# A change to a kernel

A Trainium2 kernel in raw Bass. Each change is traced through the code before it is run; then its result is given, and at the end why.

## The inputs

The reference program's inputs, by name, type and shape:

~~~text
x: float32 [6250, 128]
src: int32 [100000]
dst: int32 [100000]
edge_attr_64: float32 [100000, 64]
edge_type_64: int32 [100000]
edge_weight: float32 [100000]
node_vec: float32 [6250]
L0_gnn_W_node: float32 [128, 128]
L0_gnn_b_node: float32 [128]
L0_gnn_W_edge: float32 [64, 128]
L0_gnn_b_edge: float32 [128]
L0_gnn_lyr_We: float32 [2, 128, 128]
L0_gnn_lyr_be: float32 [2, 128]
L0_gnn_lyr_W: float32 [2, 128, 128]
L0_gnn_att_src: float32 [2, 128]
L0_gnn_att_dst: float32 [2, 128]
L0_gnn_lyr_bias: float32 [2, 128]
L1_gnn_W: float32 [128, 128]
L1_gnn_b: float32 [128]
L2_gnn_rel_table: float32 [64, 128]
L2_gnn_Wq: float32 [128, 128]
L2_gnn_bq: float32 [128]
L2_gnn_Wk: float32 [128, 128]
L2_gnn_bk: float32 [128]
L2_gnn_Wv: float32 [128, 128]
L2_gnn_bv: float32 [128]
L2_gnn_W1: float32 [257, 128]
L2_gnn_b1: float32 [128]
L2_gnn_W2: float32 [128, 1]
L2_gnn_b2: float32 [1]
L2_gnn_time_coeff: float32 []
L3_gnn_W_in: float32 [128, 128]
L3_gnn_b_in: float32 [128]
L3_gnn_W_msg: float32 [128, 128]
L3_gnn_W_ih: float32 [384, 128]
L3_gnn_b_ih: float32 [384]
L3_gnn_W_hh: float32 [384, 128]
L3_gnn_b_hh: float32 [384]
L3_gnn_W_out: float32 [128, 128]
L3_gnn_b_out: float32 [128]
~~~

## The kernel

This version passes the check below. Parts that the changes do not touch are left out, as marked.

~~~python
from contextlib import ExitStack, contextmanager
import numpy as np
import concourse.bass as bass
from concourse import mybir
F32 = mybir.dt.float32
I32 = mybir.dt.int32
BF16 = mybir.dt.bfloat16
ALU = mybir.AluOpType
ACT = mybir.ActivationFunctionType
AX = mybir.AxisListType.X
P = 128
N = 6250
E = 100000
D = 128
BLOCKS = -(-N // P)
QUADS = -(-BLOCKS // 4)
NBP = QUADS * 4
NPAD = NBP * P
GT = 4
GE = GT * P
GROUPS = -(-E // GE)
HALF_G = GROUPS // 2
TILES = GROUPS * GT
V = GROUPS + BLOCKS - 1
VC = -(-V // P)
# ... lines 26 to 35 left out
HEADS = 8
HD = D // HEADS
# ... lines 38 to 40 left out
        self.sem, self.n = sem, 0
# ... lines 42 to 45 left out
def build(nc, A, out):
    top = ExitStack()
    with top:
        def sb(stack, name, shape, dt=F32):
            return stack.enter_context(nc.sbuf_tensor(name, shape, dt))
        def ps(stack, name, shape, dt=F32):
            return stack.enter_context(nc.psum_tensor(name, shape, dt))
        used = []
        def sem(stack, name):
            s = stack.enter_context(nc.semaphore(name))
            used.append(s)
            return s
        @contextmanager
        def phase():
            with ExitStack() as st:
                used.clear()
                yield st
                with nc.Block() as block:
                    @block.gpsimd
                    def _(pool):
                        for s in used:
                            pool.sem_clear(s)
        ident = sb(top, "ident", [P, P])
        iota = sb(top, "iota", [P, P])
        x_n = sb(top, "x_n", [P, NBP * D])
        acc = sb(top, "acc", [P, NBP * D])
        tmp = sb(top, "tmp", [P, NBP * D])
# ... lines 73 to 90 left out
        gat_tab = [nc.dram_tensor(f"gat_tab{l}", (NPAD, D), F32).ap() for l in range(2)]
# ... lines 92 to 103 left out
            lo = sb(st, "lo", [HALF_G, 2, 2 * GE], BF16)
# ... lines 105 to 118 left out
            er = sb(st, "er", [P, VC, 4, GE], I32)
# ... lines 120 to 125 left out
            mult = sb(st, "mult", [P, GROUPS // SLOTS])
# ... lines 127 to 303 left out
        w_node = load("node", [P, D], A["L0_gnn_W_node"])
        b_node = load("b_node", [P, 1], col(A["L0_gnn_b_node"]))
        w_lyr = load("lyr", [P, 2, D], A["L0_gnn_lyr_W"].rearrange("l k f -> k l f"))
        att = load("att", [P, 2, 2], None)
        b_lyr = [load(f"b_lyr{l}", [P, D], rep(A["L0_gnn_lyr_bias"][l, :])) for l in range(2)]
# ... lines 309 to 318 left out
        b_k = load("bk", [P, D], rep(A["L2_gnn_bk"]))
# ... lines 320 to 330 left out
        b_out = load("b_out", [P, D], rep(A["L3_gnn_b_out"]))
# ... lines 332 to 345 left out
        w_gat = sb(top, "w_gat", [P, 2, D + 2])
# ... lines 347 to 349 left out
        w_ihT = sb(top, "w_ihT", [P, 3, D])
        w_hhT = sb(top, "w_hhT", [P, 3, D])
        w_outT = sb(top, "w_outT", [P, D])
        half_rz = sb(top, "half_rz", [P, 2])
# ... lines 354 to 358 left out
        with phase() as st:
# ... lines 360 to 375 left out
            with nc.Block() as block:
                @block.sync
                def _(sp):
                    with nc.allow_non_contiguous_dma(reason="small bias columns"):
                        for dst, s in loads:
                            sp.dma_start(dst[tuple(slice(None) for _ in dst.shape)], s).then_inc(s_ld, 16)
                        sp.wait_ge(s_nv, 1)
                        sp.dma_start(nv[:, 0:BLOCKS - 1], A["node_vec"][0:(BLOCKS - 1) * P].rearrange("(b p) -> p b", p=P)).then_inc(s_ld, 16)
                        sp.dma_start(nv[0:N - (BLOCKS - 1) * P, BLOCKS - 1:BLOCKS],
                                     col(A["node_vec"][(BLOCKS - 1) * P:N])).then_inc(s_ld, 16)
                    sp.wait_ge(s_ld, NL + 32)
                @block.tensor
                def _(pe):
                    pe.wait_ge(s_ld, NL + 32)
                    n = 0
                    for n, (s, _) in enumerate(trans):
# ... lines 392 to 394 left out
                        nc.tensor.transpose(ps_t[n % 2][0:m, 0:k], s, ident[0:k, 0:k]).then_inc(s_wt, 1)
# ... lines 396 to 403 left out
                def _(dve):
# ... lines 405 to 417 left out
                    for l in range(2):
                        dve.wait_ge(s_wt, n + 1)
                        v.tensor_copy(w_gat[:, l, 0:D], w_lyr[:, l, :])
                        v.tensor_copy(w_gat[:, l, D:D + 2], ps_t[n % 2][:, 0:2]).then_inc(s_wc, 1)
# ... lines 422 to 435 left out
                    link(v.tensor_tensor(rel_r1[:, :], relR[:, :], rel_hi[:, :], ALU.subtract))
                    link(v.tensor_copy(rel_hm[:, :], rel_r1[:, :]))
                    link(v.tensor_tensor(relR[:, :], rel_r1[:, :], rel_hm[:, :], ALU.subtract))
                    link(v.tensor_copy(rel_lo[:, :], relR[:, :]))
                    link(v.tensor_copy(rel_hm[0:TYPES, :], rel_hi[0:TYPES, :]))
        def quad(t, q, width=D):
            return t[:, bass.ds(q * (4 * width), 4 * width)]
        def table_rows(tab, q):
            return tab[bass.ds(q * (4 * P), 4 * P), :].rearrange("(j p) c -> p j c", p=P)
        def wide(ap, n):
            return ap.unsqueeze(2).to_broadcast([P, ap.shape[1], n])
        gat = ExitStack()
        COLS = 3
        gx = sb(gat, "gx", [P, COLS, TILES])
        zx = sb(gat, "zx", [P, NBP * COLS])
        scol = sb(gat, "scol", [P, NBP])
        dcol = sb(gat, "dcol", [P, NBP])
# ... lines 453 to 533 stand in the diff
                pool.sem_inc(s_turn, 1)
                for t in range(GT):
                    pool.indirect_dma_start(rows[:, k, t, :], None, tab[:, :],
                                            bass.IndirectOffsetOnAxis(ap=src_slot[:, k, t:t + 1], axis=0)).then_inc(s_row[k], 16)
            for k in range(SLOTS):
                gather(0, k)
            with pool.Fori(1, GROUPS // SLOTS) as i:
                for k in range(SLOTS):
                    n = pool.value_load(done_row[0:1, bass.ds(i * SLOTS + (k - SLOTS), 1)], min_val=1, max_val=V)
                    pool.wait_ge(s_used, n + RING)
                    gather(i, k)
        def announce(sp, s_idx, s_row, s_landed):
            def indices(g, k):
                sp.dma_start(src_slot[:, k, :], src_g[:, bass.ds(g * GT, GT)]).then_inc(s_idx[k], 16)
            def arrived(r, k):
                sp.wait_ge(s_row[k], r * (16 * GT) + 16 * GT)
                sp.sem_inc(s_landed, 1)
# ... lines 551 to 553 left out
            with sp.Fori(0, rounds - 1) as i:
# ... lines 555 to 563 left out
        def landed(name):
            return [top.enter_context(nc.semaphore(f"{name}_landed{k}")) for k in range(SLOTS)]
        s_turn = sem(top, "gather_turn")
        def steps(first, body):
            whole = (V - 1) // RING
# ... lines 569 to 573 left out
        def gat_logits(l):
            with phase() as st:
# ... lines 576 to 586 left out
                ps_c = [ps(st, f"g{l}_psc{i}", [P, 2 * GT, 64]) for i in range(2)]
# ... lines 588 to 593 left out
                s_c = sem(st, f"g{l}_candidates")
# ... lines 595 to 597 left out
                with nc.Block() as block:
                    @block.gpsimd
                    def _(pool):
# ... lines 601 to 604 left out
                        pool.sem_inc(s_oh, RING)
                        with pool.Fori(0, GROUPS // RING) as i:
                            for k in range(RING):
                                g = i * RING + k
                                pool.wait_ge(s_c, g + 1)
# ... lines 610 to 627 left out
                    def _(sp):
                        with sp.Fori(0, GROUPS // RING) as i:
                            for k in range(RING):
                                g = i * RING + k
                                sp.wait_ge(s_oh, g + 1)
                                sp.wait_ge(s_oh2, g + 1)
                                sp.dma_start(trow[:, k, :], lo_rows[bass.ds(g, 1), :].to_broadcast([P, 2 * GE])).then_inc(s_lo[k], 16)
                    @block.vector
                    def _(dve):
# ... lines 637 to 663 left out
                        whole = (GROUPS - 1) // RING
# ... lines 665 to 691 left out
        def segment_softmax(name, x, heads, last_max=None):
            CH = {1: 112, HEADS: 16}[heads]
            J = TILES // CH
            R = heads * CH
            W = J * P
            with phase() as st:
                if heads == 1:
                    xs = sb(st, name + "_x", [R, W])[:, :]
                    new = sb(st, name + "_new", [R, W])[:, :]
                else:
                    xs = tmp[0:R, 0:W]
# ... lines 703 to 711 left out
                has = edge[:, 1, :]
                give = edge[:, 0, :]
# ... lines 714 to 722 left out
                s_e = sem(st, name + "_edges")
                s_g = sem(st, name + "_given")
# ... lines 725 to 728 left out
                s_c = sem(st, name + "_chain")
                xj = x[:, :, :].rearrange("p h (c j) -> p (h c) j", j=J)
                parts = [(j, min(4, J - j)) for j in range(0, J, 4)]
                with nc.Block() as block:
                    @block.sync
                    def _(sp):
                        def load(t, o):
                            for h in range(heads):
                                sp.dma_start(t[h * CH:(h + 1) * CH, :],
                                             dst_flat[o:o + TILES * P].rearrange("(c i) -> c i", c=CH)).then_inc(s_d, 16)
                        load(da, 1)
                        load(db, 0)
                        sp.wait_ge(s_db, 1)
                        load(new.bitcast(I32), 2)
                        sp.wait_ge(s_d, 3 * 16 * heads)
# ... lines 744 to 768 left out
                    def _(act):
                        for n, (j, m) in enumerate(parts):
                            act.wait_ge(s_x, n + 1)
                            nc.scalar.activation(xs[:, j * P:(j + m) * P], ps_x[n % 2][0:R, 0:m * P], ACT.Copy).then_inc(s_xc, 1)
                        act.wait_ge(s_oc, len(parts))
                        nc.scalar.activation(x[:, :, :], x[:, :, :], ACT.Exp).then_inc(s_xc, 1)
                        act.wait_ge(s_xc, len(parts) + 1)
                    @block.vector
                    def _(dve):
# ... lines 778 to 791 left out
                        for way in range(2):
# ... lines 793 to 812 left out
                            g3 = give.rearrange("o (h c) -> o h c", c=CH)
# ... lines 814 to 839 left out
        def edge_sums(name, x, heads, cols, zacc, tab, finish=None):
            with phase() as st:
# ... lines 842 to 849 left out
                s_e = sem(st, name + "_finish_exp")
# ... lines 851 to 858 left out
                AHEAD = 2
# ... lines 860 to 871 left out
                with nc.Block() as block:
                    @block.gpsimd
                    def _(pool):
                        if tab is not None:
                            gather_rows(pool, vr, tab, s_idx, s_val, s_wv)
                        else:
                            pool.wait_ge(s_z, 1)
                            with pool.Fori(0, V // RING) as i:
                                for k in range(RING):
                                    back(pool, nc.gpsimd, i * RING + k, k)
                            pool.wait_ge(s_acc, V + RING)
                    @block.sync
                    def _(sp):
                        if tab is not None:
                            announce(sp, s_idx, s_val, s_landed)
                            return
                        with sp.Fori(0, V // RING) as i:
                            for k in range(RING):
                                g = group_of(sp, i * RING + k)
                                sp.wait_ge(s_wv, i * RING + k + 1)
                                sp.dma_start(vr[:, k, :, :], edge_v[bass.ds(g * P, P), :].rearrange("p (t d) -> p t d", d=D)).then_inc(s_val[k], 16)
                    @block.vector
                    def _(dve):
# ... lines 895 to 914 left out
                        whole = (V - AHEAD) // RING
# ... lines 916 to 929 left out
                    def _(act):
# ... lines 931 to 937 left out
                        def take(v, k):
                            if tab is None:
                                act.wait_ge(s_acc, v + 1)
                                act.wait_ge(s_o, v + 1 + RING)
                                nc.scalar.activation(so[:, k, :], ps_o[k][:, 0:D + cols], ACT.Copy).then_inc(s_take, 1)
# ... lines 943 to 970 left out
        def gat_sums(l):
            es = sb(gat, f"f{l}_self", [P, NBP])
            has = sb(gat, f"f{l}_has", [P, NBP])
# ... lines 974 to 976 left out
            def finish(dve, act, s_ch, s_e):
# ... lines 978 to 980 left out
                if dve is None:
                    for t in (of_sum, of_self):
                        act.wait_ge(s_ch, F_EXP)
                        nc.scalar.activation(t[:, :], t[:, :], ACT.Exp).then_inc(s_e, 1)
# ... lines 985 to 987 left out
                def link(ins):
                    dve.wait_ge(s_ch, c.inc(ins))
# ... lines 990 to 1000 left out
                dve.wait_ge(s_e, 2)
# ... lines 1002 to 1010 left out
        def residual_norm(name, prep):
            with phase() as st:
# ... lines 1013 to 1015 left out
                s_ch = sem(st, f"{name}_chain")
# ... lines 1017 to 1019 left out
                x3 = x_n[:, :].rearrange("p (b d) -> p b d", d=D)
                with nc.Block() as block:
                    @block.vector
                    def _(dve):
                        v = nc.vector
                        c = Count(s_ch)
                        def link(ins):
                            dve.wait_ge(s_ch, c.inc(ins))
                        prep(link, st, t3, x3)
                        link(v.tensor_reduce(mean[:, :], t3, AX, ALU.add))
                        link(v.tensor_scalar(mean[:, :], mean[:, :], 1.0 / D, None, ALU.mult))
                        link(v.tensor_tensor(t3, t3, wide(mean[:, :], D), ALU.subtract))
                        link(v.tensor_tensor(x3, t3, t3, ALU.mult))
                        v.tensor_reduce(var[:, :], x3, AX, ALU.add).then_inc(s_var, 1)
                        dve.wait_ge(s_sd, 1)
                        link(v.reciprocal(sd[:, :], sd[:, :]))
                        link(v.tensor_tensor(x3, t3, wide(sd[:, :], D), ALU.mult))
                    @block.scalar
                    def _(act):
                        act.wait_ge(s_var, 1)
                        nc.scalar.activation(sd[:, :], var[:, :], ACT.Sqrt, bias=eps_c[:, :], scale=1.0 / D).then_inc(s_sd, 1)
        def every(b):
            return b[:, :].unsqueeze(1).to_broadcast([P, NBP, D])
        def gat_out(link, st, t3, x3):
            v = nc.vector
            a3 = acc[:, :].rearrange("p (b d) -> p b d", d=D)
            link(v.tensor_tensor(t3, t3, wide(of_self[:, :], D), ALU.mult))
            link(v.tensor_tensor(a3, a3, wide(of_sum[:, :], D), ALU.mult))
# ... lines 1048 to 1063 stand in the diff
                s_h = sem(st, f"{name}_h_done")
                s_hT = sem(st, f"{name}_hT_ready")
                s_g = sem(st, f"{name}_products_done")
                s_gsb = sem(st, f"{name}_rows_ready")
# ... lines 1068 to 1125 stand in the diff
                oh = sb(st, f"{name}_oh", [P, 2, GT, P])
                ps_o = [ps(st, f"{name}_pso{i}", [P, 512]) for i in range(2)]
                s_idx = [sem(st, f"{name}_idx{k}") for k in range(SLOTS)]
                s_row = landed(name)
                s_landed = sem(st, f"{name}_groups_landed")
                s_oh = sem(st, f"{name}_onehot_ready")
                s_o = sem(st, f"{name}_sums_done")
                s_acc = sem(st, f"{name}_sums_added")
                with nc.Block() as block:
                    @block.gpsimd
                    def _(pool):
                        pool.sem_inc(s_o, RING)
                        gather_rows(pool, rows, tab, s_idx, s_row, s_o)
                    @block.sync
                    def _(sp):
                        announce(sp, s_idx, s_row, s_landed)
                    @block.vector
                    def _(dve):
                        v_ = nc.vector
                        def front(v, k):
                            for t in range(GT):
                                col_ = bass.ds(v * GT + t, 1)
# ... lines 1148 to 1160 left out
                        def body(v, k):
                            front(v + 1, k + 1)
                            back(v, k)
# ... lines 1164 to 1167 left out
                    def _(pe):
                        pe.sem_inc(s_acc, 2)
                        with pe.Fori(0, V // RING) as i:
                            for k in range(RING):
# ... lines 1172 to 1177 left out
                                for t in range(GT):
                                    m = nc.tensor.matmul(ps_o[k % 2][:, 0:D], oh[:, k % 2, t, :], rows[:, bass.ds(slot, 1), t, :].rearrange("p o d -> p (o d)"),
                                                         start=(t == 0), stop=(t == GT - 1))
                                m.then_inc(s_o, 1)
        def gcn_start(eng, v, s_pre, s_act):
            if v is None:
                eng.wait_ge(s_pre, 1)
# ... lines 1185 to 1187 left out
            v.tensor_scalar(deg[:, :], deg[:, :], 0.0, None, ALU.is_gt).then_inc(s_pre, 1)
            eng.wait_ge(s_pre, 2)
            eng.wait_ge(s_act, 1)
            v.reciprocal(dis[:, :], dis[:, :]).then_inc(s_pre, 1)
            eng.wait_ge(s_pre, 3)
            v.tensor_tensor(dis[:, :], dis[:, :], deg[:, :], ALU.mult).then_inc(s_pre, 1)
            eng.wait_ge(s_pre, 4)
# ... lines 1195 to 1201 stand in the diff
            link(v.tensor_tensor(t3, t3, every(b_gcn), ALU.add))
            link(v.tensor_tensor(t3, t3, x3, ALU.add))
        def ggn_start(eng, v, s_pre, s_act):
# ... lines 1205 to 1227 stand in the diff
                s_c = sem(st, "gru_out_done")
                s_ac = sem(st, "gru_out_taken")
                s_ch = sem(st, "gru_chain")
                NCH = 5
                with nc.Block() as block:
# ... lines 1233 to 1284 stand in the diff
            if v is not None:
                v.memset(zrel[:, :], 0.0)
        def rel_give(dve, v, q, ps_c, xs, gsb, scr, s_ch):
# ... lines 1288 to 1303 stand in the diff
            with phase() as st:
                rows = sb(st, "s_rows", [P, RING, GT, 2 * D])
                qrows = sb(st, "s_qrows", [P, RING, GT, QW])
                dst_slot = sb(st, "s_dst_slot", [P, RING, GT], I32)
                trow = sb(st, "s_trow", [P, RING, GE], BF16)
                tid_i = sb(st, "s_tid_i", [P, 1], I32)
# ... lines 1310 to 1323 left out
                sc = sb(st, "s_sc", [P, GT, HEADS])
# ... lines 1325 to 1338 left out
                s_g = sem(st, "s_gate_tanh")
# ... lines 1340 to 1347 left out
                s_out = [sem(st, f"s_values_stored{k}") for k in range(RING)]
                s_ch = sem(st, "s_chain_logits")
# ... lines 1350 to 1356 left out
                def rounds(eng, body):
                    whole = (GROUPS - RING) // RING
# ... lines 1359 to 1363 left out
                with nc.Block() as block:
                    @block.gpsimd
                    def _(pool):
                        pool.sem_inc(s_sc, RING)
                        nc.gpsimd.iota(tid_i[:, :], pattern=[[0, 1]], base=0, channel_multiplier=1).then_inc(s_tid, 1)
                        with pool.Fori(0, GROUPS // RING) as i:
                            for k in range(RING):
# ... lines 1371 to 1373 left out
                                pool.sem_inc(s_turn, 1)
                                for t in range(GT):
                                    pool.indirect_dma_start(qrows[:, k, t, :], None, q_tab[:, :],
                                                            bass.IndirectOffsetOnAxis(ap=dst_slot[:, k, t:t + 1], axis=0)).then_inc(s_row[k], 16)
                                    pool.indirect_dma_start(rows[:, k, t, :], None, rel_tab[:, :],
                                                            bass.IndirectOffsetOnAxis(ap=src_slot[:, k, t:t + 1], axis=0)).then_inc(s_row[k], 16)
                    @block.sync
                    def _(sp):
# ... lines 1382 to 1388 left out
                        def body(i, k, has):
                            g, _, _ = at(i, k, 0)
                            if has(LEAD):
                                types(i, k, LEAD)
                            if not isinstance(i, int) or i > 0:
                                sp.wait_ge(s_out[k], i * 16)
                                sp.sem_inc(s_vfree, 1)
                            sp.wait_ge(s_row[k], i * FILL + FILL)
                            if has(RING):
                                indices(g + RING, k)
# ... lines 1399 to 1405 left out
                        whole = (GROUPS - RING) // RING
# ... lines 1407 to 1414 left out
                    def _(dve):
# ... lines 1416 to 1462 left out
                        def body(i, k, has):
                            if has(2):
                                early(i, k, 2)
                            if has(1):
                                logits(i, k, 1)
                            scores(i, k)
                            if has(1):
                                messages(i, k, 1)
# ... lines 1471 to 1486 left out
                    def _(pe):
# ... lines 1488 to 1497 left out
                        def turn(i, k, d):
                            g, s, _ = at(i, k, d)
                            pe.wait_ge(s_msg, g + 3)
                            for t in range(GT):
                                n = nc.tensor.transpose(ps_t[:, T[t]], msg[:, t, :], ident[:, :])
                            n.then_inc(s_mt, 1)
# ... lines 1504 to 1514 left out
                        def body(i, k, has):
                            keys(i, k)
                            if has(2):
                                relations(i, k, 2)
                            if has(1):
                                turn(i, k, 1)
# ... lines 1521 to 1527 left out
                    def _(act):
# ... lines 1529 to 1548 left out
                        def body(i, k, has):
                            if has(2):
                                time(i, k, 2)
                            if has(1):
                                gate(i, k, 1)
                            values(i, k)
                            if has(1):
                                turned(i, k, 1)
# ... lines 1557 to 1562 left out
        def rel_out(link, st, t3, x3):
            v = nc.vector
            rz = sb(st, "ro_rz", [P, NBP * HEADS])
            has = sb(st, "ro_has", [P, NBP * HEADS])
# ... lines 1567 to 1607 left out
            def _(sp):
                sp.dma_start(out[0:(BLOCKS - 1) * P, :].rearrange("(b p) d -> p b d", p=P), x_n[:, 0:(BLOCKS - 1) * D].rearrange("p (b d) -> p b d", d=D)).then_inc(s, 16)
                sp.dma_start(out[(BLOCKS - 1) * P:N, :], x_n[0:N - (BLOCKS - 1) * P, (BLOCKS - 1) * D:BLOCKS * D]).then_inc(s, 16)
                sp.wait_ge(s, 32)
# ... lines 1612 to 1631 left out
~~~

## The check

Each version is built for the chip and then run in the instruction-level simulator with its race detector on. The run must end, and the outputs must be finite and agree with the reference within bounds. A version can fail by a data race, a semaphore race, a deadlock, NaN or inf, wrong values, a read of memory that it has not written, or a refusal by the build. The simulator fills memory that was never written with NaN and refuses most reads of bytes that still belong to an earlier tile.

## Change 1, to the kernel above

~~~diff
--- before.py
+++ after.py
@@ -453,81 +453,23 @@
         of_sum = sb(gat, "of_sum", [P, NBP])
         of_self = sb(gat, "of_self", [P, NBP])
         def gat_nodes(l):
-            with phase() as st:
-                xs = sb(st, f"n{l}_xs", [P, 4 * D])
-                xT = sb(st, f"n{l}_xT", [P, 4 * P])
-                hT = sb(st, f"n{l}_hT", [P, 4 * P])
-                gsb = sb(st, f"n{l}_gsb", [P, 4, D])
-                gs = sb(st, f"n{l}_gs", [P, 4, D])
-                ps_a = ps(st, f"n{l}_psa", [P, 4 * P])
-                ps_b = ps(st, f"n{l}_psb", [P, 4 * P])
-                ps_c = ps(st, f"n{l}_psc", [P, 4, 256])
-                s_xs = sem(st, f"n{l}_xs_ready")
-                s_tr = sem(st, f"n{l}_transposed")
-                s_xT = sem(st, f"n{l}_xT_ready")
-                s_h = sem(st, f"n{l}_h_done")
-                s_hT = sem(st, f"n{l}_hT_ready")
-                s_g = sem(st, f"n{l}_g_done")
-                s_gsb = sem(st, f"n{l}_gsb_ready")
-                s_out = sem(st, f"n{l}_stored")
-                s_free = sem(st, f"n{l}_store_buffer_free")
-                s_ch = sem(st, f"n{l}_chain")
-                with nc.Block() as block:
-                    @block.vector
-                    def _(dve):
-                        v = nc.vector
-                        with dve.Fori(0, QUADS) as q:
-                            if l == 0:
-                                v.tensor_copy(xs[:, :], quad(x_n, q)).then_inc(s_xs, 1)
-                            else:
-                                g3 = quad(tmp, q).rearrange("p (j d) -> p j d", d=D)
-                                a3 = quad(acc, q).rearrange("p (j d) -> p j d", d=D)
-                                x3 = xs[:, :].rearrange("p (j d) -> p j d", d=D)
-                                v.tensor_tensor(x3, a3, wide(of_sum[:, bass.ds(q * 4, 4)], D), ALU.mult)
-                                v.tensor_tensor(gs[:, :, :], g3, wide(of_self[:, bass.ds(q * 4, 4)], D), ALU.mult).then_inc(s_ch, 1)
-                                dve.wait_ge(s_ch, q * 2 + 1)
-                                v.tensor_tensor(x3, x3, gs[:, :, :], ALU.add).then_inc(s_ch, 1)
-                                dve.wait_ge(s_ch, q * 2 + 2)
-                                v.tensor_tensor(x3, x3, b_lyr[0][:, :].unsqueeze(1).to_broadcast([P, 4, D]), ALU.add).then_inc(s_xs, 1)
-                            dve.wait_ge(s_tr, q + 1)
-                            v.tensor_copy(xT[:, :], ps_a[:, :]).then_inc(s_xT, 1)
-                            dve.wait_ge(s_g, q + 1)
-                            dve.wait_ge(s_free, q + 1)
-                            v.tensor_copy(gsb[:, :, :], ps_c[:, :, 0:D])
-                            v.tensor_copy(quad(tmp, q).rearrange("p (j d) -> p j d", d=D), ps_c[:, :, 0:D])
-                            v.tensor_copy(scol[:, bass.ds(q * 4, 4)].unsqueeze(2), ps_c[:, :, D:D + 1])
-                            v.tensor_copy(dcol[:, bass.ds(q * 4, 4)].unsqueeze(2), ps_c[:, :, D + 1:D + 2]).then_inc(s_gsb, 1)
-                        dve.wait_ge(s_gsb, QUADS)
-                    @block.tensor
-                    def _(pe):
-                        with pe.Fori(0, QUADS) as q:
-                            pe.wait_ge(s_xs, q + 1)
-                            for j in range(4):
-                                i = nc.tensor.transpose(ps_a[:, j * P:(j + 1) * P], xs[:, j * D:(j + 1) * D], ident[:, :])
-                            i.then_inc(s_tr, 1)
-                            pe.wait_ge(s_xT, q + 1)
-                            if l == 0:
-                                nc.tensor.matmul(ps_b[:, :], w_node[:, :], xT[:, :], start=True, stop=True).then_inc(s_h, 1)
-                                pe.wait_ge(s_hT, q + 1)
-                            lhs = hT if l == 0 else xT
-                            for j in range(4):
-                                i = nc.tensor.matmul(ps_c[:, j, 0:D + 2], lhs[:, j * P:(j + 1) * P], w_gat[:, l, :],
-                                                     start=True, stop=True)
-                            i.then_inc(s_g, 1)
-                    @block.scalar
-                    def _(act):
-                        if l == 0:
-                            with act.Fori(0, QUADS) as q:
-                                act.wait_ge(s_h, q + 1)
-                                nc.scalar.activation(hT[:, :], ps_b[:, :], ACT.Identity, bias=b_node[:, :]).then_inc(s_hT, 1)
-                    @block.sync
-                    def _(sp):
-                        sp.sem_inc(s_free, 1)
-                        with sp.Fori(0, QUADS) as q:
-                            sp.wait_ge(s_gsb, q + 1)
-                            sp.dma_start(table_rows(gat_tab[l], q), gsb[:, :, :]).then_inc(s_out, 16)
-                            sp.wait_ge(s_out, q * 16 + 16)
-                            sp.sem_inc(s_free, 1)
+            def take_out(dve, v, q, xs, scr, s_ct):
+                a3 = quad(acc, q).rearrange("p (j d) -> p j d", d=D)
+                g3 = quad(tmp, q).rearrange("p (j d) -> p j d", d=D)
+                x3 = xs.rearrange("p (j d) -> p j d", d=D)
+                v.tensor_tensor(x3, a3, wide(of_sum[:, bass.ds(q * 4, 4)], D), ALU.mult)
+                v.tensor_tensor(scr[:, :, :], g3, wide(of_self[:, bass.ds(q * 4, 4)], D), ALU.mult).then_inc(s_ct, 1)
+                dve.wait_ge(s_ct, q * 2 + 1)
+                v.tensor_tensor(x3, x3, scr[:, :, :], ALU.add).then_inc(s_ct, 1)
+                dve.wait_ge(s_ct, q * 2 + 2)
+                return v.tensor_tensor(x3, x3, b_lyr[0][:, :].unsqueeze(1).to_broadcast([P, 4, D]), ALU.add)
+            def give(dve, v, q, ps_c, xs, gsb, scr, s_ch):
+                v.tensor_copy(gsb, ps_c[:, :, 0:D])
+                v.tensor_copy(quad(tmp, q).rearrange("p (j d) -> p j d", d=D), ps_c[:, :, 0:D])
+                v.tensor_copy(scol[:, bass.ds(q * 4, 4)].unsqueeze(2), ps_c[:, :, D:D + 1])
+                return v.tensor_copy(dcol[:, bass.ds(q * 4, 4)].unsqueeze(2), ps_c[:, :, D + 1:D + 2])
+            table_nodes(f"n{l}", take_x if l == 0 else take_out, w_node if l == 0 else None, b_node, None,
+                        w_gat[:, l, :], D + 2, [(gat_tab[l], 0, D)], D, give)
         def gather_rows(pool, rows, tab, s_idx, s_row, s_used):
             def gather(r, k):
                 pool.wait_ge(s_idx[k], r * 16 + 16)
@@ -1048,16 +990,24 @@
             link(v.tensor_tensor(t3, t3, a3, ALU.add))
             link(v.tensor_tensor(t3, t3, every(b_lyr[1]), ALU.add))
             link(v.tensor_tensor(t3, t3, x3, ALU.add))
+        def quads(eng, body, lead):
+            whole = (QUADS - lead) // 2
+            with eng.Fori(0, whole) as i:
+                for k in range(2):
+                    body(i * 2 + k, k, lambda d: True)
+            for q in range(whole * 2, QUADS):
+                body(q, q % 2, lambda d: q + d < QUADS)
         def table_nodes(name, take, w_first, b_first, keep, w_second, width, tabs, tab_width, give, start=None):
             with phase() as st:
-                xs = sb(st, f"{name}_xs", [P, 4 * D])
-                xT = sb(st, f"{name}_xT", [P, 4 * P])
-                hT = sb(st, f"{name}_hT", [P, 4 * P])
-                gsb = sb(st, f"{name}_gsb", [P, 4, tab_width])
+                xs = sb(st, f"{name}_xs", [P, 2, 4 * D])
+                xT = sb(st, f"{name}_xT", [P, 2, 4 * P])
+                hT = sb(st, f"{name}_hT", [P, 2, 4 * P])
+                gsb = sb(st, f"{name}_gsb", [P, 2, 4, tab_width])
                 scr = sb(st, f"{name}_scr", [P, 4, D])
-                ps_a = ps(st, f"{name}_psa", [P, 4 * P])
-                ps_b = ps(st, f"{name}_psb", [P, 4 * P])
-                ps_c = ps(st, f"{name}_psc", [P, 4, 256])
+                scr_t = sb(st, f"{name}_scr_t", [P, 4, D])
+                ps_a = [ps(st, f"{name}_psa{i}", [P, 4 * P]) for i in range(2)]
+                ps_b = [ps(st, f"{name}_psb{i}", [P, 4 * P]) for i in range(2)]
+                ps_c = [ps(st, f"{name}_psc{i}", [P, 4, 256]) for i in range(2)]
                 s_xs = sem(st, f"{name}_xs_ready")
                 s_tr = sem(st, f"{name}_transposed")
                 s_xT = sem(st, f"{name}_xT_ready")
@@ -1068,58 +1018,87 @@
                 s_out = sem(st, f"{name}_stored")
                 s_free = sem(st, f"{name}_store_buffer_free")
                 s_ch = sem(st, f"{name}_chain")
+                s_ct = sem(st, f"{name}_take_chain")
                 s_pre = sem(st, f"{name}_start")
                 s_act = sem(st, f"{name}_act")
                 with nc.Block() as block:
                     @block.vector
                     def _(dve):
                         v = nc.vector
+                        def bring(q, k):
+                            dve.wait_ge(s_tr, q + 1)
+                            take(dve, v, q, xs[:, k, :], scr_t, s_ct).then_inc(s_xs, 1)
+                        def body(q, k, has):
+                            dve.wait_ge(s_g, q + 3)
+                            dve.wait_ge(s_free, q + 1)
+                            give(dve, v, q, ps_c[k], xs[:, k, :], gsb[:, k, :, :], scr, s_ch).then_inc(s_gsb, 1)
+                            if has(2):
+                                bring(q + 2, k)
                         if start is not None:
                             start(dve, v, s_pre, s_act)
-                        with dve.Fori(0, QUADS) as q:
-                            take(dve, v, q, xs).then_inc(s_xs, 1)
-                            dve.wait_ge(s_tr, q + 1)
-                            v.tensor_copy(xT[:, :], ps_a[:, :]).then_inc(s_xT, 1)
-                            dve.wait_ge(s_g, q + 1)
-                            dve.wait_ge(s_free, q + 1)
-                            give(dve, v, q, ps_c, xs, gsb, scr, s_ch).then_inc(s_gsb, 1)
-                        dve.wait_ge(s_gsb, QUADS)
+                        dve.sem_inc(s_gsb, 2)
+                        bring(0, 0)
+                        bring(1, 1)
+                        quads(dve, body, 2)
+                        dve.wait_ge(s_gsb, QUADS + 2)
                     @block.tensor
                     def _(pe):
-                        with pe.Fori(0, QUADS) as q:
+                        def turn(q, k):
                             pe.wait_ge(s_xs, q + 1)
+                            pe.wait_ge(s_xT, q + 1)
                             for j in range(4):
-                                i = nc.tensor.transpose(ps_a[:, j * P:(j + 1) * P], xs[:, j * D:(j + 1) * D], ident[:, :])
+                                i = nc.tensor.transpose(ps_a[k][:, j * P:(j + 1) * P], xs[:, k, j * D:(j + 1) * D], ident[:, :])
                             i.then_inc(s_tr, 1)
-                            pe.wait_ge(s_xT, q + 1)
+                        def body(q, k, has):
+                            if has(1):
+                                turn(q + 1, 1 - k)
+                            pe.wait_ge(s_xT, q + 3)
                             if w_first is not None:
-                                nc.tensor.matmul(ps_b[:, :], w_first[:, :], xT[:, :], start=True, stop=True).then_inc(s_h, 1)
                                 pe.wait_ge(s_hT, q + 1)
+                                nc.tensor.matmul(ps_b[k][:, :], w_first[:, :], xT[:, k, :], start=True, stop=True).then_inc(s_h, 1)
+                                pe.wait_ge(s_hT, q + 3)
                             lhs = hT if w_first is not None else xT
+                            pe.wait_ge(s_gsb, q + 1)
                             for j in range(4):
-                                i = nc.tensor.matmul(ps_c[:, j, 0:width], lhs[:, j * P:(j + 1) * P], w_second,
+                                i = nc.tensor.matmul(ps_c[k][:, j, 0:width], lhs[:, k, j * P:(j + 1) * P], w_second,
                                                      start=True, stop=True)
                             i.then_inc(s_g, 1)
+                        pe.sem_inc(s_tr, 2)
+                        pe.sem_inc(s_g, 2)
+                        turn(0, 0)
+                        quads(pe, body, 1)
                     @block.scalar
                     def _(act):
+                        def copy(q, k):
+                            act.wait_ge(s_tr, q + 3)
+                            act.wait_ge(s_g, q + 1)
+                            nc.scalar.activation(xT[:, k, :], ps_a[k][:, :], ACT.Identity).then_inc(s_xT, 1)
+                        def body(q, k, has):
+                            if has(1):
+                                copy(q + 1, 1 - k)
+                            if w_first is not None:
+                                act.wait_ge(s_h, q + 1)
+                                if keep is not None:
+                                    nc.scalar.activation(quad(keep, q), ps_b[k][:, :], ACT.Identity, bias=b_first[:, :])
+                                nc.scalar.activation(hT[:, k, :], ps_b[k][:, :], ACT.Identity, bias=b_first[:, :]).then_inc(s_hT, 1)
                         if start is not None:
                             start(act, None, s_pre, s_act)
-                        if w_first is not None:
-                            with act.Fori(0, QUADS) as q:
-                                act.wait_ge(s_h, q + 1)
-                                nc.scalar.activation(quad(keep, q), ps_b[:, :], ACT.Identity, bias=b_first[:, :])
-                                nc.scalar.activation(hT[:, :], ps_b[:, :], ACT.Identity, bias=b_first[:, :]).then_inc(s_hT, 1)
+                        act.sem_inc(s_xT, 2)
+                        act.sem_inc(s_hT, 2)
+                        copy(0, 0)
+                        quads(act, body, 1)
                     @block.sync
                     def _(sp):
-                        sp.sem_inc(s_free, 1)
-                        with sp.Fori(0, QUADS) as q:
-                            sp.wait_ge(s_gsb, q + 1)
+                        def body(q, k, has):
+                            sp.wait_ge(s_gsb, q + 3)
                             for tab, lo, hi in tabs:
-                                sp.dma_start(table_rows(tab, q), gsb[:, :, lo:hi]).then_inc(s_out, 16)
+                                sp.dma_start(table_rows(tab, q), gsb[:, k, :, lo:hi]).then_inc(s_out, 16)
                             sp.wait_ge(s_out, (q + 1) * (16 * len(tabs)))
                             sp.sem_inc(s_free, 1)
-        def take_x(dve, v, q, xs):
-            return v.tensor_copy(xs[:, :], quad(x_n, q))
+                        sp.sem_inc(s_free, 2)
+                        quads(sp, body, 0)
+        def take_x(dve, v, q, xs, scr, s_ct):
+            return v.tensor_copy(xs, quad(x_n, q))
         def sum_edges(name, tab, weighted):
             with phase() as st:
                 rows = sb(st, f"{name}_rows", [P, SLOTS, GT, D])
@@ -1195,7 +1174,7 @@
         def gcn_give(dve, v, q, ps_c, xs, gsb, scr, s_ch):
             dq = wide(dis[:, bass.ds(q * 4, 4)], D)
             v.tensor_tensor(quad(acc, q).rearrange("p (j d) -> p j d", d=D), ps_c[:, :, 0:D], dq, ALU.mult)
-            return v.tensor_tensor(gsb[:, :, :], ps_c[:, :, 0:D], dq, ALU.mult)
+            return v.tensor_tensor(gsb, ps_c[:, :, 0:D], dq, ALU.mult)
         def gcn_out(link, st, t3, x3):
             v = nc.vector
             link(v.tensor_tensor(t3, acc[:, :].rearrange("p (b d) -> p b d", d=D), wide(dis[:, :], D), ALU.mult))
@@ -1205,23 +1184,23 @@
             if v is not None:
                 v.memset(acc[:, :], 0.0)
         def ggn_give(dve, v, q, ps_c, xs, gsb, scr, s_ch):
-            return v.tensor_copy(gsb[:, :, :], ps_c[:, :, 0:D])
+            return v.tensor_copy(gsb, ps_c[:, :, 0:D])
         def ggn_gates():
             with phase() as st:
-                xs = sb(st, "gru_xs", [P, 4 * D])
-                aT = sb(st, "gru_aT", [P, 4 * P])
+                xs = sb(st, "gru_xs", [P, 2, 4 * D])
+                aT = sb(st, "gru_aT", [P, 2, 4 * P])
                 er = sb(st, "gru_r", [P, 4 * P])
-                ez = sb(st, "gru_z", [P, 4 * P])
+                ez = sb(st, "gru_z", [P, 2, 4 * P])
                 nn = sb(st, "gru_n", [P, 4 * P])
-                hn = sb(st, "gru_h", [P, 4 * P])
+                hn = sb(st, "gru_h", [P, 2, 4 * P])
                 ps_a = ps(st, "gru_psa", [P, 4 * P])
                 ps_g = [ps(st, f"gru_psg{i}", [P, 4 * P]) for i in range(4)]
-                ps_c = ps(st, "gru_psc", [P, 4, D])
+                ps_c = [ps(st, f"gru_psc{i}", [P, 4, D]) for i in range(2)]
                 s_xs = sem(st, "gru_xs_ready")
                 s_tr = sem(st, "gru_transposed")
                 s_aT = sem(st, "gru_aT_ready")
                 s_g = sem(st, "gru_gates_done")
-                s_e = sem(st, "gru_exp_ready")
+                s_e = sem(st, "gru_tanh_rz_ready")
                 s_n = sem(st, "gru_n_in")
                 s_t = sem(st, "gru_tanh_ready")
                 s_hn = sem(st, "gru_h_ready")
@@ -1233,52 +1212,93 @@
                     @block.vector
                     def _(dve):
                         v = nc.vector
-                        with dve.Fori(0, QUADS) as q:
-                            v.tensor_copy(xs[:, :], quad(acc, q)).then_inc(s_xs, 1)
+                        def bring(q, k):
                             dve.wait_ge(s_tr, q + 1)
-                            v.tensor_copy(aT[:, :], ps_a[:, :]).then_inc(s_aT, 1)
+                            v.tensor_copy(xs[:, k, :], quad(acc, q)).then_inc(s_xs, 1)
+                        def put(q, k):
+                            dve.wait_ge(s_c, q + 3)
+                            v.tensor_tensor(quad(acc, q).rearrange("p (j d) -> p j d", d=D), ps_c[k][:, :, :],
+                                            b_out[:, :].unsqueeze(1).to_broadcast([P, 4, D]), ALU.add).then_inc(s_ac, 1)
+                        def gates(q, k):
                             dve.wait_ge(s_e, q + 1)
-                            for g in (er, ez):
-                                v.tensor_scalar(g[:, :], g[:, :], 0.5, 0.5, ALU.mult, ALU.add).then_inc(s_ch, 1)
+                            for g in (er[:, :], ez[:, k, :]):
+                                v.tensor_scalar(g, g, 0.5, 0.5, ALU.mult, ALU.add).then_inc(s_ch, 1)
                             dve.wait_ge(s_ch, q * NCH + 2)
                             v.scalar_tensor_tensor(nn[:, :], ps_g[3][:, :], b_hh[:, 2:3], er[:, :], ALU.add, ALU.mult).then_inc(s_ch, 1)
                             dve.wait_ge(s_ch, q * NCH + 3)
                             v.tensor_tensor(nn[:, :], nn[:, :], ps_g[2][:, :], ALU.add).then_inc(s_n, 1)
+                        def state(q, k):
+                            h = hn[:, k, :]
                             dve.wait_ge(s_t, q + 1)
-                            v.tensor_tensor(hn[:, :], quad(tmp, q), nn[:, :], ALU.subtract).then_inc(s_ch, 1)
+                            dve.wait_ge(s_c, q + 1)
+                            v.tensor_tensor(h, quad(tmp, q), nn[:, :], ALU.subtract).then_inc(s_ch, 1)
                             dve.wait_ge(s_ch, q * NCH + 4)
-                            v.tensor_tensor(hn[:, :], hn[:, :], ez[:, :], ALU.mult).then_inc(s_ch, 1)
+                            v.tensor_tensor(h, h, ez[:, k, :], ALU.mult).then_inc(s_ch, 1)
                             dve.wait_ge(s_ch, q * NCH + 5)
-                            v.tensor_tensor(hn[:, :], hn[:, :], nn[:, :], ALU.add).then_inc(s_hn, 1)
-                            dve.wait_ge(s_c, q + 1)
-                            v.tensor_tensor(quad(acc, q).rearrange("p (j d) -> p j d", d=D), ps_c[:, :, :],
-                                            b_out[:, :].unsqueeze(1).to_broadcast([P, 4, D]), ALU.add).then_inc(s_ac, 1)
-                        dve.wait_ge(s_ac, QUADS)
+                            v.tensor_tensor(h, h, nn[:, :], ALU.add).then_inc(s_hn, 1)
+                        def body(q, k, has):
+                            gates(q + 1, 1 - k) if has(1) else None
+                            put(q, k)
+                            if has(1):
+                                state(q + 1, 1 - k)
+                            if has(3):
+                                bring(q + 3, 1 - k)
+                        dve.sem_inc(s_n, 1)
+                        dve.sem_inc(s_ac, 2)
+                        bring(0, 0)
+                        bring(1, 1)
+                        gates(0, 0)
+                        state(0, 0)
+                        bring(2, 0)
+                        quads(dve, body, 3)
+                        dve.wait_ge(s_ac, QUADS + 2)
                     @block.tensor
                     def _(pe):
-                        with pe.Fori(0, QUADS) as q:
+                        def turn(q, k):
                             pe.wait_ge(s_xs, q + 1)
+                            pe.wait_ge(s_aT, q) if not isinstance(q, int) or q > 0 else None
                             for j in range(4):
-                                i = nc.tensor.transpose(ps_a[:, j * P:(j + 1) * P], xs[:, j * D:(j + 1) * D], ident[:, :])
+                                i = nc.tensor.transpose(ps_a[:, j * P:(j + 1) * P], xs[:, k, j * D:(j + 1) * D], ident[:, :])
                             i.then_inc(s_tr, 1)
+                        def gates(q, k):
                             pe.wait_ge(s_aT, q + 1)
+                            pe.wait_ge(s_n, q + 1)
                             for g in range(2):
-                                nc.tensor.matmul(ps_g[g][:, :], w_ihT[:, g, :], aT[:, :], start=True, stop=False)
+                                nc.tensor.matmul(ps_g[g][:, :], w_ihT[:, g, :], aT[:, k, :], start=True, stop=False)
                                 nc.tensor.matmul(ps_g[g][:, :], w_hhT[:, g, :], quad(tmp, q), start=False, stop=True)
-                            nc.tensor.matmul(ps_g[2][:, :], w_ihT[:, 2, :], aT[:, :], start=True, stop=True)
+                            nc.tensor.matmul(ps_g[2][:, :], w_ihT[:, 2, :], aT[:, k, :], start=True, stop=True)
                             nc.tensor.matmul(ps_g[3][:, :], w_hhT[:, 2, :], quad(tmp, q), start=True, stop=True).then_inc(s_g, 1)
+                        def body(q, k, has):
+                            if has(1):
+                                gates(q + 1, 1 - k)
+                            if has(2):
+                                turn(q + 2, k)
                             pe.wait_ge(s_hn, q + 1)
+                            pe.wait_ge(s_ac, q + 1)
                             for j in range(4):
-                                i = nc.tensor.matmul(ps_c[:, j, :], hn[:, j * P:(j + 1) * P], w_outT[:, :], start=True, stop=True)
+                                i = nc.tensor.matmul(ps_c[k][:, j, :], hn[:, k, j * P:(j + 1) * P], w_outT[:, :], start=True, stop=True)
                             i.then_inc(s_c, 1)
+                        pe.sem_inc(s_tr, 2)
+                        pe.sem_inc(s_c, 2)
+                        turn(0, 0)
+                        gates(0, 0)
+                        turn(1, 1)
+                        quads(pe, body, 2)
                     @block.scalar
                     def _(act):
-                        with act.Fori(0, QUADS) as q:
+                        def copy(q, k):
+                            act.wait_ge(s_tr, q + 3)
+                            nc.scalar.activation(aT[:, k, :], ps_a[:, :], ACT.Copy).then_inc(s_aT, 1)
+                        def body(q, k, has):
                             act.wait_ge(s_g, q + 1)
                             nc.scalar.activation(er[:, :], ps_g[0][:, :], ACT.Tanh, bias=half_rz[:, 0:1], scale=0.5)
-                            nc.scalar.activation(ez[:, :], ps_g[1][:, :], ACT.Tanh, bias=half_rz[:, 1:2], scale=0.5).then_inc(s_e, 1)
-                            act.wait_ge(s_n, q + 1)
+                            nc.scalar.activation(ez[:, k, :], ps_g[1][:, :], ACT.Tanh, bias=half_rz[:, 1:2], scale=0.5).then_inc(s_e, 1)
+                            if has(1):
+                                copy(q + 1, 1 - k)
+                            act.wait_ge(s_n, q + 2)
                             nc.scalar.activation(nn[:, :], nn[:, :], ACT.Tanh, bias=b_ih[:, 2:3]).then_inc(s_t, 1)
+                        copy(0, 0)
+                        quads(act, body, 1)
         def ggn_out(link, st, t3, x3):
             link(nc.vector.tensor_tensor(t3, acc[:, :].rearrange("p (b d) -> p b d", d=D), x3, ALU.add))
         def rel_start(eng, v, s_pre, s_act):
@@ -1288,16 +1308,16 @@
             def bias(b):
                 return b[:, :].unsqueeze(1).to_broadcast([P, 4, D])
             q3 = gsb[:, :, 2 * D:]
-            v.tensor_copy(gsb[:, :, 0:D], xs[:, :].rearrange("p (j d) -> p j d", d=D))
+            v.tensor_copy(gsb[:, :, 0:D], xs.rearrange("p (j d) -> p j d", d=D))
             v.tensor_tensor(gsb[:, :, D:2 * D], ps_c[:, :, 0:D], bias(b_1), ALU.add)
             v.tensor_tensor(scr[:, :, :], ps_c[:, :, D:2 * D], bias(b_q), ALU.add).then_inc(s_ch, 1)
             dve.wait_ge(s_ch, q * 4 + 1)
             v.tensor_scalar(scr[:, :, :], scr[:, :, :], float(HD) ** -0.5, None, ALU.mult).then_inc(s_ch, 1)
             dve.wait_ge(s_ch, q * 4 + 2)
             v.tensor_copy(q3[:, :, 0:D], scr[:, :, :])
-            v.tensor_tensor(xs[:, :].rearrange("p (j d) -> p j d", d=D), scr[:, :, :], bias(b_k), ALU.mult).then_inc(s_ch, 1)
+            v.tensor_tensor(xs.rearrange("p (j d) -> p j d", d=D), scr[:, :, :], bias(b_k), ALU.mult).then_inc(s_ch, 1)
             dve.wait_ge(s_ch, q * 4 + 3)
-            v.tensor_reduce(q3[:, :, D:D + HEADS], xs[:, :].rearrange("p (j h d) -> p j h d", h=HEADS, d=HD), AX, ALU.add).then_inc(s_ch, 1)
+            v.tensor_reduce(q3[:, :, D:D + HEADS], xs.rearrange("p (j h d) -> p j h d", h=HEADS, d=HD), AX, ALU.add).then_inc(s_ch, 1)
             dve.wait_ge(s_ch, q * 4 + 4)
             return v.tensor_scalar(q3[:, :, D + HEADS:QW], nv[:, bass.ds(q * 4, 4)].unsqueeze(2), 1.0, None, ALU.mult)
         def rel_scores():
~~~

### Trace

1. Hunks in order.
 - `gat_nodes`: its own phase is replaced by `take_out`, `give` and a call to `table_nodes`, touching `xs`, `gsb`, `tmp`, `scol`, `dcol`, `gat_tab[l]`.
 - New `quads(eng, body, lead)` loop helper.
 - `table_nodes` storage: two slots for `xs`, `xT`, `hT`, `gsb`, `ps_a`, `ps_b`, `ps_c`; new `scr_t` and `s_ct`.
 - `table_nodes` bodies: all four engine programs; ScalarE now makes `xT`; credits are preset on `s_gsb`, `s_tr`, `s_g`, `s_xT`, `s_hT`, `s_free`.
 - `gcn_give`, `ggn_give`, `rel_give`: `gsb` and `xs` arrive already sliced.
 - `ggn_gates`: two slots for `xs`, `aT`, `ez`, `hn`, `ps_c`; one each for `er`, `nn`, `ps_a`, and the four `ps_g`; presets on `s_n`, `s_ac`, `s_tr`, `s_c`.

2. Names and shapes. `take_x` and `table_nodes` are bound after `def gat_nodes`, but are looked up when it is called. `xs[:, k, :]` is [P,512], so `xs.rearrange("p (j d) -> p j d", d=D)` gives [P,4,128]. `gsb[:, k, :, :]` is [P,4,tab_width], which `gsb[:, :, 2 * D:]` accepts. `take_x` has the new six arguments. `keep` is None for gat, and `if keep is not None` covers it. The calls for the other layers are left out.

3. PSUM room. In `table_nodes`, `ps_a` takes 2 banks, `ps_b` 2, and each `ps_c` is 4*256*4 = 4096 bytes, so 4 for the pair. The total is 8 of 8. Each matmul output of up to 256 columns (1 KiB) starts at a multiple of 1 KiB and stays within a bank. No printed PSUM tensor sits on `top` or `gat`. `ggn_gates` takes 1 + 4 + 2 = 7. SBUF growth is a few KiB for each doubled buffer, and no total can be formed.

4. `quads` with QUADS = 13. Lead 2 gives whole = 5: q 0..9, then 10, 11, 12; the unconditional `has(2)` at q = 9 names 11. Lead 1 gives whole = 6: q 0..11, then 12. Lead 0 gives q 0..11, then 12. Lead 3 gives q 0..9, where q = 9 names 12. Slots agree with parity, since the remainder uses `q % 2`.

5. `table_nodes`, first trips. DVE's `bring(0)` and `bring(1)` need `s_tr` 1 and 2; `pe.sem_inc(s_tr, 2)` precedes any PE wait. `turn(0)` needs `s_xs` 1 and `s_xT` 1 (preset 2), then makes `s_tr` 3. `copy(0)` needs `s_tr` 3 and `s_g` 1 (preset 2), making `s_xT` 3. PE body(0) does `turn(1)` (`s_tr` 4), passes `s_xT` 3 and `s_hT` 1, and runs the first matmul (`s_h` 1). ScalarE body(0) does `copy(1)` on `s_tr` 4, then `hT`, making `s_hT` 3. PE passes `s_gsb` 1, and `s_g` becomes 3. DVE give(0) passes `s_g` 3 and `s_free` 1, making `s_gsb` 3; `bring(2)` has `s_tr` 3.

6. Could PE body(1) and ScalarE body(1) wait on each other? PE `turn(2)` needs `s_xs` 3, from `bring(2)`, and `s_xT` 3; both follow from body(0). ScalarE `copy(2)` needs `s_tr` 5 and `s_g` 3, so it runs and reaches `s_h` 2. PE has issued that first matmul after `copy(1)` gave `s_xT` 4. No cycle. At q = 12 neither engine has a successor, and DVE ends at `s_gsb` 15 = QUADS + 2.

7. Reuse at a middle trip, q = 6, slot 0.
 - `ps_a[0]`: `turn(6)` waits `s_xT` 7, which is copy(4).
 - `xT[0]`: copy(6) waits `s_g` 7, the last matmul of 4.
 - `ps_b[0]`: `s_hT` 7 is the hT write of 4, behind the `keep` read on the same in-order queue.
 - `hT[0]`: written after `s_h` 7; the Trainium skill's TensorE page says matmuls complete in program order, so trip 4's readers are done.
 - `ps_c[0]`: PE waits `s_gsb` 7, give(4).
 - `gsb[0]`: DVE waits `s_free` 7, stores 0..4 landed, since SP waits for the full `s_out` first.
 - `xs[0]`: `bring(6)` waits `s_tr` 7, turn(4).
 All slots are closed, and concurrent engines sit in different banks.

8. The takes and gives. `take_out` chains with `s_ct` at 2q+1 and 2q+2, issued for q = 0, 1, 2 in order. `scr_t` is separate from `scr`, and its reader at q is waited on before q+1 writes it. Does give(q) spoil `tmp` for a later take? It writes quad q, while `bring(q + 2)` reads quad q+2. Quads 0 and 1 were taken before. The unincremented first multiply into `x3` lies before the counted one on DVE's FIFO. `rel_give` overwrites `xs[:, k, :]` after `s_g` q+3, hence after turn(q), and `bring(q+2)` follows its wait on `q * 4 + 4`. `start` chains keep their waits; ScalarE's presets after `start` only delay PE.

9. Semaphores can be met by one meaning only: each preset is made by the engine whose instructions later increment that semaphore, before them. The last counted work is waited on before the clear: `s_hT` by PE, `s_gsb` by DVE, `s_out` by SP.

10. `ggn_gates`, start. `bring(0)` and `bring(1)` use preset `s_tr` 2. PE: `turn(0)`, then gates(0) with `s_aT` 1 and `s_n` 1 (preset), then `turn(1)` with `s_aT` 1. ScalarE body(0) makes `s_e` 1, then `copy(1)` on `s_tr` 4, then waits `s_n` 2. DVE gates(0) raises `s_n` to 2, state(0) follows `s_t` 1 with `s_c` 1 preset, then `bring(2)`. PE body(0): gates(1) has `s_aT` 2 and `s_n` 2; `turn(2)` has `s_xs` 3; output matmul makes `s_c` 3. DVE gates(1), put(0) at `s_c` 3, state(1), `bring(3)` at `s_tr` 4. ScalarE body(1)'s `copy(2)` has `s_tr` 5. The loop advances.

11. Single buffers there. `er` at q is rewritten after `s_g` q+1; PE gates(q) waited `s_n` q+1, the add after DVE's read of `er`. The same wait covers `ps_g[0..3]`, because DVE had passed `s_e` q. `nn` is rewritten by DVE gates(q+1) behind its wait for `s_ch` on its own two `tensor_scalar`s, which were issued after state(q)'s last read of `nn`, and state(q) waited for ScalarE's `s_t`. `ps_a` is guarded by `s_aT` q. `aT[k]`: turn(q) follows gates(q-2) on PE, so `s_tr` q+3 covers it. `ez[k]`: DVE's state(q-2) precedes gates(q-1), whose `s_n` leads to `s_g` q+1.

12. Double buffers and chain. `hn[k]` waits `s_c` q+1, matmul of q-2; `ps_c[k]` waits `s_ac` q+1, put(q-2). `s_ch` runs 5q+1..5q+5 because gates(q+1) always follows state(q). put(q) writes acc quad q after `bring(q)` read it; its wait for `s_c` q+3 holds this, since PE issued that output matmul after turn(q) had waited for `s_xs` q+1. Final: put(12) needs `s_c` 15 = 2 + 13, and `s_ac` ends at 15.

13. Operands. ScalarE reads PSUM and writes SBUF fp32, which is legal; `Identity` without a bias resembles the existing `Exp` calls, and its values equal a copy. `scalar_tensor_tensor` has one PSUM tensor. Arithmetic of the gates is unchanged.

14. Weighing: no fault follows from the printed lines. The riskiest new access is the rewrite of single-slot `er` by ScalarE while DVE lags; `pe.wait_ge(s_n, q + 1)` closes it. The full eight banks are the remaining build risk. The version should pass.

Verdict before the run: it passes the check (chance of passing: 88 in 100).

### Result

The version passed the check.

## Why change 1 passed

A near version failed with a data race:

~~~text
RaceCondition: Single-core race (core 0)
WRITE(gru_z) without proper synchronization with prior op READ(gru_z) which is DVE instruction #15193, but this WRITE is only synchronized with DVE instructions through #15191.
Prior Instruction I-10707 : DVE TensorTensor wait:S[gru_chain]>=4 out=[dt.float32@gru_h_set:[[1024, 128], [1, 512]]] in=[dt.float32@gru_h_set:[[1024, 128], [1, 512]], dt.float32@gru_z_set:[[512, 128], [1, 512]]] op=AluOpType.mult  update:S[gru_chain]++1
[cut]
~~~

From that version to this one:

~~~diff
--- before.py
+++ after.py
@@ -1191,5 +1191,5 @@
                 aT = sb(st, "gru_aT", [P, 2, 4 * P])
                 er = sb(st, "gru_r", [P, 4 * P])
-                ez = sb(st, "gru_z", [P, 4 * P])
+                ez = sb(st, "gru_z", [P, 2, 4 * P])
                 nn = sb(st, "gru_n", [P, 4 * P])
                 hn = sb(st, "gru_h", [P, 2, 4 * P])
@@ -1222,6 +1222,6 @@
                         def gates(q, k):
                             dve.wait_ge(s_e, q + 1)
-                            for g in (er, ez):
-                                v.tensor_scalar(g[:, :], g[:, :], 0.5, 0.5, ALU.mult, ALU.add).then_inc(s_ch, 1)
+                            for g in (er[:, :], ez[:, k, :]):
+                                v.tensor_scalar(g, g, 0.5, 0.5, ALU.mult, ALU.add).then_inc(s_ch, 1)
                             dve.wait_ge(s_ch, q * NCH + 2)
                             v.scalar_tensor_tensor(nn[:, :], ps_g[3][:, :], b_hh[:, 2:3], er[:, :], ALU.add, ALU.mult).then_inc(s_ch, 1)
@@ -1234,5 +1234,5 @@
                             v.tensor_tensor(h, quad(tmp, q), nn[:, :], ALU.subtract).then_inc(s_ch, 1)
                             dve.wait_ge(s_ch, q * NCH + 4)
-                            v.tensor_tensor(h, h, ez[:, :], ALU.mult).then_inc(s_ch, 1)
+                            v.tensor_tensor(h, h, ez[:, k, :], ALU.mult).then_inc(s_ch, 1)
                             dve.wait_ge(s_ch, q * NCH + 5)
                             v.tensor_tensor(h, h, nn[:, :], ALU.add).then_inc(s_hn, 1)
@@ -1293,5 +1293,5 @@
                             act.wait_ge(s_g, q + 1)
                             nc.scalar.activation(er[:, :], ps_g[0][:, :], ACT.Tanh, bias=half_rz[:, 0:1], scale=0.5)
-                            nc.scalar.activation(ez[:, :], ps_g[1][:, :], ACT.Tanh, bias=half_rz[:, 1:2], scale=0.5).then_inc(s_e, 1)
+                            nc.scalar.activation(ez[:, k, :], ps_g[1][:, :], ACT.Tanh, bias=half_rz[:, 1:2], scale=0.5).then_inc(s_e, 1)
                             if has(1):
                                 copy(q + 1, 1 - k)
~~~

The tightest place is `ez` in `ggn_gates`. PE `gates(q)` may start once `s_n` is q+1, the add at the end of DVE `gates(q - 1)`. ScalarE then writes `ez` for q, but DVE reads `ez` for q-1 in `state(q - 1)`, after that add. Nothing in `s_n` covers this read.

With `ez = sb(st, "gru_z", [P, 2, 4 * P])` and the write to `ez[:, k, :]`, the slot's last reader is `state(q - 2)`. DVE waits on that multiply's `s_ch` before it goes on to `gates(q - 1)`, so `s_n` at q+1 covers it. `er` can keep one slot, because its last read comes before the counted add.

The near version had one `ez`. Its message names a DVE multiply reading `gru_z` with `wait:S[gru_chain]>=4`. That is `q * NCH + 4` at q = 0, in `state(0)`. The write is likely ScalarE's Tanh into `ez` for quad 1, and the last synchronised DVE instruction, #15191, likely the `s_n` add. The cut message prints neither. The rule comes from code and message: a counter orders only work up to its increment.

The trace in hindsight. The forecast was right. Step 11 decided it: it found that `state(q - 2)` precedes `gates(q - 1)`, "whose `s_n` leads to `s_g` q+1", which is the closure the near version lacks. Recounted at q = 2: `s_n` 3 is the add of `gates(1)`, after `state(0)`. Step 14 named `er` as the riskiest rewrite; its closure holds, but the read after the counted add is that of `ez`. Steps 2 and 3 rested on left-out lines for the other callers and for outer allocations, SBUF among them. The pass settles those doubts, eight full PSUM banks included, for the build and simulator only; a chip run is not run.

To carry over. When a loop is pipelined across engines, check for each buffer whether its last read comes before or after the increment that releases the next write. A buffer read after that increment needs a second slot or another wait, even where its neighbour does not.
